# A change to a kernel

A Trainium2 kernel in raw Bass. Each change is traced through the code before it is run; then its result is given, and at the end why.

## The inputs

From the reference program:

~~~python
kernel_name = 'mk_gnn_preln_d1_gnn_r8_d11a39'
_drawn_inputs = setup_inputs
def setup_inputs(seed: int=0):
    np.random.seed(seed)
    _w = jnp.asarray
    def _rec_inputs():
        import jax
        import jax.numpy as jnp
        _gk = jax.random.key(seed)
        x = -0.0005121 + 1.001 * jax.random.normal(jax.random.fold_in(_gk, 1), (6250, 64), jnp.float32)
        src = jax.random.randint(jax.random.fold_in(_gk, 2), (200000,), 0, 6250, jnp.int32)
        dst = jax.random.randint(jax.random.fold_in(_gk, 3), (200000,), 0, 6250, jnp.int32)
        _o = jnp.argsort(dst, stable=True)
        src = src[_o]
        dst = dst[_o]
        edge_type_16 = jax.random.randint(jax.random.fold_in(_gk, 12), (200000,), 0, 16, jnp.int32)
        return (x, src, dst, edge_type_16)
    x, src, dst, edge_type_16 = _rec_inputs()
    def _L0_gnn_setup():
        import jax, jax.numpy as jnp
        import numpy as np
        N_NODES = 6250
        N_EDGES = 100000
        D_IN = 64
        D_OUT = 64
        NUM_RELS = 16
        key = jax.random.key(seed)
        k1, k2, k3, k4, k5 = jax.random.split(key, 5)
        feat = jax.random.normal(k1, (N_NODES, D_IN), dtype=jnp.float32)
        weight = jax.random.normal(k2, (NUM_RELS, D_IN, D_OUT), dtype=jnp.float32) * 0.05
        src = jax.random.randint(k3, (N_EDGES,), 0, N_NODES, dtype=jnp.int32)
        dst = jax.random.randint(k4, (N_EDGES,), 0, N_NODES, dtype=jnp.int32)
        etypes = jax.random.randint(k5, (N_EDGES,), 0, NUM_RELS, dtype=jnp.int32)
        return {'feat': feat, 'weight': weight, 'src': src, 'dst': dst, 'etypes': etypes}
    _L0_gnn_all = _L0_gnn_setup()
    _L0_gnn_in = {k: v for k, v in _L0_gnn_all.items() if k in ('weight',)}
    del _L0_gnn_all
    return {'x': x, 'src': src, 'dst': dst, 'edge_type_16': edge_type_16, 'L0_gnn_weight': _L0_gnn_in['weight']}
def setup_inputs(seed=0):
    import zlib
    import numpy as np
    out = dict(_drawn_inputs(seed))
    spreads = {}
    factors = {}
    for name, (base, spread) in spreads.items():
        noise = np.random.default_rng([zlib.crc32(name.encode()), seed]).standard_normal(out[name].shape)
        drawn = base * np.exp(spread * noise) if base else spread * noise
        out[name] = jnp.asarray(drawn.astype(out[name].dtype))
    for name, factor in factors.items():
        out[name] = (out[name] * factor).astype(out[name].dtype)
    return out
~~~

## The kernel

This version passes the check below. Parts that the changes do not touch are left out, as marked.

~~~python
import itertools
from contextlib import ExitStack
import numpy as np
import concourse.bass as bass
import concourse.mybir as mybir
F32 = mybir.dt.float32
F16 = mybir.dt.float16
BF16 = mybir.dt.bfloat16
I32 = mybir.dt.int32
ALU = mybir.AluOpType
ACT = mybir.ActivationFunctionType
AX = mybir.AxisListType.X
P = 128
EPS = 1e-5
BANK = 512
def spread(t, n):
    return t.rearrange("p (m o) -> p m o", o=1).to_broadcast([t.shape[0], t.shape[1], n])
def repeat(t, n):
    return t.rearrange("p (o m) -> p o m", o=1).to_broadcast([t.shape[0], n, t.shape[1]])
def gnn_program(nc, x, src, dst, etype, weight, out):
    N, D = x.shape
    E = src.shape[0]
    R = weight.shape[0]
    NT = -(-N // P)
    NLAST = N - (NT - 1) * P
# ... lines 26 to 36 stand in the diff
    S_END = NS * SEDGE
    PJ, PW, PRING, PHOTS = 6, 32, 8, 6
    PEDGE = PJ * P
    NP = -(-(E - S_END) // PEDGE)
    PREST = E - S_END - (NP - 1) * PEDGE
    PFIRST = (PEDGE - PREST) // P
    PSKIP = PEDGE - PREST - PFIRST * P
    tiles_of = lambda m: range(PFIRST if m == NP - 1 else 0, PJ)
    rows_of = lambda m, j: slice(PSKIP if m == NP - 1 and j == PFIRST else 0, P)
    BCR = 2
    PAIRS = -(-NT // 2)
    TRING = 3
    NFULL = N // NT
    NODD = N - NFULL * NT
# ... lines 51 to 80 stand in the diff
        return (k - 1) // 5 + 1 if k < T_PIECES and (k - 1) % 5 == 0 and (k - 1) // 5 + 1 < PAIRS else None
    def product(k):
        i = (k - 1) // 5
# ... lines 84 to 86 left out
    EREM = E - (ET - 1) * P
    EB = -(-ET // P)
    GST = 8
# ... lines 90 to 94 left out
    PALL = sum(len(tiles_of(m)) for m in range(NP))
    before = lambda m: m * PJ
    marks, starts, now = [], [], 0.0
    for i, (n, c) in enumerate(STREAM):
        if c == 0:
            starts.append(now)
        now += 0.1
# ... lines 102 to 108 stand in the diff
            for b in banks_of(last_n, last_c):
# ... lines 110 to 116 stand in the diff
        if n >= 2 and n % 2 == 0 and c == weigh_at[n]:
# ... lines 118 to 129 stand in the diff
    batches = [[m for m in range(NP) if batch[m] == k] for k in range(NPR // 2 + 1)]
    adds_of = lambda k: GR * (k >= 1) + len(batches[k])
    added_by = lambda k: sum(adds_of(i) for i in range(k + 1))
    def target_bank(k):
        return ps[(7, 5)[k % 2]]
# ... lines 135 to 141 stand in the diff
        return max((v for v in range(max(0, u - 3), u) if gather_bank(v) == gather_bank(u)), default=-1)
    table = nc.dram_tensor("table", [NT * P * R, D], F32).ap()
    rel_dram = nc.dram_tensor("rel_dram", [NPR * SQ, P], F16).ap()
    ctx = ExitStack()
    sb = lambda name, shape, dt=F32: ctx.enter_context(nc.sbuf_tensor(name, shape, dt))
    sem = lambda name: ctx.enter_context(nc.semaphore(name))
    with ctx:
        x_sb = sb("x_sb", [P, NT, D])
        h_sb = sb("h_sb", [P, NT, D])
        res = h_sb
        parts = sb("parts", [P, NT, ROW], BF16)
        w_cat = sb("w_cat", [P, R, D])
        ident = sb("ident", [P, P])
# ... lines 155 to 165 stand in the diff
        iota_key = sb("iota_key", [P, R * SW], F16)
        iota_slot = sb("iota_slot", [P, P], F16)
        iota_range = sb("iota_range", [P, SQ], F16)
        iota_win = sb("iota_win", [P, PW])
        node_id = sb("node_id", [P, SK])
        tri = sb("tri", [P, P], F16)
        ones = sb("ones", [P, P], F16)
# ... lines 173 to 175 left out
        excess = sb("excess", [P, 3])
# ... lines 177 to 188 left out
        at = 0
# ... lines 190 to 199 left out
        g_nat = {name: u1[:, i * EB * P:(i + 1) * EB * P] for i, name in enumerate(("src", "typ", "dst", "row", "dstf"))}
# ... lines 201 to 207 left out
        agg = u2[:, a0:a0 + GR * KEYS].rearrange("p (s c) -> p s c", s=GR)
        a0 += GR * KEYS
        slot_hot = u2[:, a0:a0 + PT * CAP // 2].bitcast(F16).rearrange("p (c z) -> p c z", z=CAP)
# ... lines 211 to 219 left out
        ps = [ctx.enter_context(nc.psum_tensor(f"ps{i}", [P, BANK], F32)) for i in range(8)]
# ... lines 221 to 223 left out
        s_w, s_wc = sem("s_w"), sem("s_wc")
        s_id, s_const, s_acc0 = sem("s_id"), sem("s_const"), sem("s_acc0")
        s_src_s, s_typ_s, s_dst_s, s_src_p, s_typ_p, s_dst_p = (
            sem(f"s_{n}") for n in ("src_s", "typ_s", "dst_s", "src_p", "typ_p", "dst_p"))
        s_ln, s_cent, s_sq0, s_sq, s_var, s_std, s_h = (sem(f"s_{n}") for n in ("ln", "cent", "sq0", "sq", "var", "std", "h"))
        s_ix, s_base_s, s_base_p, s_row_s, s_row_p = (sem(f"s_{n}") for n in ("ix", "base_s", "base_p", "row_s", "row_p"))
        s_nat_q, s_nat_k, s_nat_p, s_turn_s, s_turned_s = (sem(f"s_{n}") for n in ("nat_q", "nat_k", "nat_p", "turn_s", "turned_s"))
        s_excess, s_excessT, s_flag = sem("s_excess"), sem("s_excessT"), sem("s_flag")
        s_rest, s_mid, s_split = sem("s_rest"), sem("s_mid"), sem("s_split")
        s_tpc, s_tev = sem("s_tpc"), sem("s_tev")
        s_tw = [sem(f"s_tw{k}") for k in range(TRING)]
        s_ranges, s_ranked, s_slots, s_vals, s_z, s_zev, s_relT, s_relrow = (
# ... lines 236 to 241 stand in the diff
        s_hotp, s_sump, s_mid_fl = sem("s_hotp"), sem("s_sump"), sem("s_mid_fl")
        s_over = sem("s_over")
        s_done, s_oT, s_half, s_res = sem("s_done"), sem("s_oT"), sem("s_half"), sem("s_res")
        s_out = [sem("s_out_sp"), sem("s_out_act")]
        s_gpad, s_gld, s_gprep, s_gT, s_gE = (sem(f"s_{n}") for n in ("gpad", "gld", "gprep", "gT", "gE"))
        s_gix, s_goh, s_gmm, s_gadd = (sem(f"s_{n}") for n in ("gix", "goh", "gmm", "gadd"))
        s_gg = [sem(f"s_gg{k}") for k in range(GST)]
# ... lines 249 to 339 left out
        def _(pool):
# ... lines 341 to 358 left out
            for c in (1, 2):
                a, b = CH[c]
                pool.wait_ge(s_cent, c + 1)
                pool.tensor_tensor(squares[:, a:b, :], centred[:, a:b, :], centred[:, a:b, :], ALU.mult).then_inc(s_sq, 1)
            for c in (0, 1):
                a, b = CH[c]
                pool.wait_ge(s_rest, c + 1)
                pool.tensor_copy(parts[:, a:b, D:2 * D], centred[:, a:b, :]).then_inc(s_mid, 1)
                pool.wait_ge(s_mid, c + 1)
                pool.tensor_tensor(parts[:, a:b, 2 * D:], centred[:, a:b, :], parts[:, a:b, D:2 * D], ALU.subtract).then_inc(s_split, 1)
            pool.wait_ge(s_split, 2)
            pool.wait_ge(s_rest, 4)
            for k in range(8):
                width = (NT * P + PW) // 8
                pool.memset(accT[:, k * width:(k + 1) * width], 0.0).then_inc(s_acc0, 1)
# ... lines 374 to 391 stand in the diff
                    pool.memset(g_nat[name][:, :], 0.0).then_inc(s_gpad, 1)
                pool.wait_ge(s_gE, len(gbanks))
                def gather(s, tiles):
                    pool.wait_ge(s_gix, s + 1)
                    pool.nop(nofuse=True)
                    for k in range(tiles):
                        rows = EREM if tiles < GST and k == tiles - 1 else P
                        pool.indirect_dma_start(
                            out=g_msg[0:rows, k, :], out_offset=None, in_=table,
                            in_offset=bass.IndirectOffsetOnAxis(ap=g_idx[0:rows, k:k + 1], axis=0),
# ... lines 402 to 407 left out
        def _(act):
# ... lines 409 to 411 left out
            for arr, name, s in ((src, "src_p", s_src_p), (etype, "typ_p", s_typ_p), (dst, "dst_p", s_dst_p)):
                there = arr[S_END:S_END + (NP - 1) * PEDGE].rearrange("(s f) -> s f", s=NP - 1)
                for low, high in ((0, PEVEN), (PEVEN, NP - 1)):
                    act.dma_start(nat[name][low:high, :].bitcast(I32), there[low:high, :]).then_inc(s, 16)
                act.dma_start(nat[name][NP - 1:NP, :].bitcast(I32), arr[E - PEDGE:E].rearrange("(s f) -> s f", s=1)).then_inc(s, 16)
# ... lines 417 to 421 left out
                act.wait_ge(s_var, c + 1)
                act.activation(stat_std[:, a:b], stat_var[:, a:b], ACT.Sqrt).then_inc(s_std, 1)
            def take_turned(n):
# ... lines 425 to 431 stand in the diff
                if k >= T_PIECES:
                    r = k - T_PIECES
                    there, a, b = (row_idx, key_p)[r // 2], r % 2 * (PJ // 2), (PJ // 2, PJ)[r % 2]
                    act.copy(there[:, a:b, :], piece_bank(k)[:, 0:(b - a) * NP].rearrange("p (j s) -> p j s", s=NP)).then_inc(s_tev, 1)
                elif turns(k) is not None:
                    i = turns(k)
                    act.copy(hT[0:D * blocks_of(i), i % 2, :], piece_bank(k)[0:D * blocks_of(i), 0:P]).then_inc(s_tev, 1)
                else:
                    i, j = product(k)
                    n = blocks_of(i)
                    if j == 0 and i >= TRING:
                        act.wait_ge(s_tw[i % TRING], 16 * (i // TRING))
                    half, t = j // n, j % n
# ... lines 445 to 451 stand in the diff
                if g >= 3:
                    act.wait_ge(s_khot, (g - 2) * SQ)
                    act.wait_ge(s_relT, g - 2)
                act.copy(z_sb[:, g % 3, :, :].rearrange("p v q -> p (v q)"), ps[6][:, 0:2 * SQ]).then_inc(s_zev, 1)
            def take_rel(g):
                act.wait_ge(s_relT, g + 1)
# ... lines 458 to 463 stand in the diff
                for j in range(5):
                    take_piece(1 + 5 * i + j)
# ... lines 466 to 478 left out
            def take_messages(n, c):
                for b in banks_of(n, c):
                    u = n * GB + b
                    act.wait_ge(s_gat, u + 1)
                    if u >= MB:
                        last_n, last_b = divmod(u - MB, GB)
                        act.wait_ge(s_agg, last_n * SQ + min(2 * last_b + 2, SQ))
                    width = min(2, SQ - 2 * b)
                    act.copy(msg_s[:, u % MB, 0:width, :].rearrange("p q c -> p (q c)"),
                             ps[gather_bank(u)][:, 0:width * ROW]).then_inc(s_gev, 1)
            def take_sums(n):
                act.wait_ge(s_agg, (n + 1) * SQ)
                g = n // 2
                if g >= 1:
                    act.wait_ge(s_fl, g)
                for a in range(2):
# ... lines 495 to 510 stand in the diff
                    act.wait_ge(s_gT, n + 1)
                    act.copy(g_row[:, a * P:b * P], ps[n % 4][:, 0:(b - a) * P])
                    act.copy(g_key[:, a * P:b * P], ps[4 + n % 4][:, 0:(b - a) * P]).then_inc(s_gE, 1)
# ... lines 514 to 516 left out
        def _(dve):
            steps = [0]
            def step(ins):
                steps[0] += 1
                ins.then_inc(s_ix, 1)
                dve.wait_ge(s_ix, steps[0])
# ... lines 523 to 569 left out
            dve.tensor_scalar(base_s[0:NS, :], min_s[0:NS, :], 0.0, float(N), ALU.max, ALU.min).then_inc(s_base_s, 1)
# ... lines 571 to 573 left out
            dve.scalar_tensor_tensor(dst_s, typ_s.bitcast(I32), float(SW), dst_s, ALU.mult, ALU.add).then_inc(s_nat_k, 1)
            def gathered_indices():
                src_p, typ_p, dst_p = (nat[n][0:NP, :] for n in ("src_p", "typ_p", "dst_p"))
                dve.wait_ge(s_dst_p, 48)
                dve.tensor_reduce(min_p[0:NP, :], dst_p.bitcast(I32), AX, ALU.min)
                step(dve.tensor_reduce(max_p[0:NP, :], dst_p.bitcast(I32), AX, ALU.max))
                dve.tensor_scalar(base_p[0:NP, :], min_p[0:NP, :], 0.0, float(N), ALU.max, ALU.min).then_inc(s_base_p, 1)
# ... lines 581 to 587 stand in the diff
                if g == 0:
                    dve.wait_ge(s_const, 8)
                    dve.wait_ge(s_turned_s, 2)
# ... lines 591 to 615 stand in the diff
            sort_ranges(0)
            variance(1)
            variance(2)
# ... lines 619 to 625 stand in the diff
            split(2)
            a, b = CH[2]
# ... lines 628 to 634 stand in the diff
                dve.wait_ge(s_bc[b], 16 * (n // BCR + 1))
                if part >= HRING:
                    last_n, last_c = divmod(part - HRING, len(HCH))
                    dve.wait_ge(s_gat, GB * last_n + -(-HCH[last_c][1] // 2))
                for k in range(SK):
                    there = min(high, (NT - k + SK - 1) // SK)
                    last = dve.tensor_scalar(hot[:, part % HRING, k, 0:(there - low) * P], bc[:, b, low * P:there * P],
                                             node_id[:, k:k + 1], None, ALU.is_equal)
                last.then_inc(s_hot, 1)
            def key_hots(n, low, high):
                dve.wait_ge(s_zev, n + 1)
                for q in range(low, high):
                    v = n * SQ + q
                    if v >= KR:
                        dve.wait_ge(s_agg, v - KR + 1)
                    dve.tensor_scalar(khot[:, v % KR, :], iota_key[:, :], z_sb[:, n % 3, 1, q:q + 1], None, ALU.is_equal).then_inc(s_khot, 1)
# ... lines 651 to 659 left out
            def add_sums(k):
# ... lines 661 to 670 left out
                _, bases = nc.values_load_multi_w_load_instructions(
# ... lines 672 to 674 left out
                if batches[k]:
                    dve.wait_ge(s_sump, batches[k][-1] + 1)
                for i, base in enumerate(bases):
                    add(slice(0, P), base, SW, slice(i * SW, (i + 1) * SW))
                if batches[k]:
                    if batches[k][0] == 0:
                        dve.wait_ge(s_row_p, 16)
                    _, bases = nc.values_load_multi_w_load_instructions(
                        base_row[0:1, NS + batches[k][0]:NS + batches[k][-1] + 1], engines=[dve.engine], min_val=0, max_val=N,
                        skip_runtime_bounds_check_because="the bases are clamped to it where they are made")
                    for m, base in zip(batches[k], bases):
# ... lines 686 to 723 stand in the diff
                    step(dve.tensor_reduce(flag[:, :], ps[6][0:1, 0:P], AX, ALU.max))
                    dve.tensor_scalar(flag_int[:, :], flag[:, :], 0.0, None, ALU.max).then_inc(s_flag, 1)
            def last_sums(dve):
                before_last = added[0]
                add_sums(NPR // 2 - 1)
                add_sums(NPR // 2)
                all_added, added[0] = added[0], before_last
                return all_added
            def general(dve):
                dve.wait_ge(s_add, last_sums(dve))
# ... lines 734 to 740 stand in the diff
                    dve.tensor_copy(g_idx[:, :], g_row[:, bass.ts(s, GST)]).then_inc(s_gix, 1)
                    for w in range(NT):
                        u = s * NT + w
                        step_key = spread(g_key[:, bass.ts(s, GST)], P)
                        dve.scalar_tensor_tensor(g_hot[:, :, :], step_key, float(-w * P), repeat(iota_slot[:, :], GST),
                                                 ALU.add, ALU.is_equal).then_inc(s_goh, 1)
                        dve.wait_ge(s_gmm, u + 1)
                        here = accT[0:D, w * P:(w + 1) * P]
                        dve.tensor_tensor(here, here, ps[0][0:D, 0:P], ALU.add).then_inc(s_gadd, 1)
# ... lines 750 to 752 left out
            for g, (a, b) in enumerate(out_groups):
                dve.wait_ge(s_oT, g + 1)
                for half in range(2):
                    for i in range(a, b, OB // 2):
# ... lines 757 to 761 left out
                        last = dve.tensor_tensor(res[:, i:i + n, :], bank[:, :, half, :], other, ALU.add)
# ... lines 763 to 766 left out
        def _(pe):
            pe.wait_ge(s_id, 2)
            pe.wait_ge(s_wc, 1)
            def piece(k):
# ... lines 771 to 781 left out
                elif turns(k) is not None:
# ... lines 783 to 787 left out
                    last = pe.transpose(bank[0:n * D, 0:P], h_sb[:, 2 * i:2 * i + n, :].rearrange("p t d -> p (t d)"), ident[:, :])
                else:
# ... lines 790 to 793 left out
                    last = pe.matmul(bank[:, :], hT[t * D:(t + 1) * D, i % 2, :],
                                     w_cat[t * D:(t + 1) * D, half * R // 2:(half + 1) * R // 2, :].rearrange("i r o -> i (r o)"),
                                     start=True, stop=True)
                last.then_inc(s_tpc, 1)
            def turn_s(n):
# ... lines 799 to 801 left out
                for j in range(a, b):
                    last = pe.transpose(ps[6 + n % 2][:, (j - a) * NS:(j - a + 1) * NS],
                                        nat[name][0:NS, j * P:(j + 1) * P], ident[0:NS, 0:NS])
                last.then_inc(s_turn_s, 1)
# ... lines 806 to 811 stand in the diff
                    pe.wait_ge(s_turned_s, 6)
                    pe.wait_ge(s_const, 8)
# ... lines 814 to 819 stand in the diff
                for j in range(SJ - 1):
                    n = SJ - 1 - j
                    earlier = of[:, :, j:j + 1, :].to_broadcast([P, 2, n, SQ])
                    last = pe.matmul(to[:, :, j + 1:, :], ones[:, :], earlier, start=False, stop=j == SJ - 2)
                last.then_inc(s_ranked, 1)
            def sort_permute(g):
                pe.wait_ge(s_slots, g + 1)
                pe.wait_ge(s_vals, g + 1)
                for j in range(SJ):
                    for a in range(2):
# ... lines 830 to 835 stand in the diff
            piece(0)
            for i in range(EARLY):
# ... lines 838 to 847 left out
                if i == 3:
                    sort_ranks(0)
# ... lines 850 to 857 stand in the diff
                    pe.wait_ge(s_tev, PIECES)
                for q in ranges_of(n, c):
                    u = n * GB + q // 2
                    part = len(HCH) * n + (q >= HCH[1][0])
                    at = q - HCH[part % 2][0]
# ... lines 863 to 872 left out
                    for t in blocks:
                        last = pe.matmul(there, hot[:, part % HRING, t - q * SK, at * P:(at + 1) * P], parts[:, t, :],
# ... lines 875 to 877 left out
            def sum_sorted(n, c):
                if n >= 1 and c == 0:
                    pe.wait_ge(s_aev, 2 * n)
                def sums(q, part, half):
                    u, v = n * GB + q // 2, n * SQ + q
                    for a in range(2):
                        rows = slice(a * CAP, (a + 1) * CAP)
                        last = pe.matmul(ps[3 + a][half * D:(half + 1) * D, :], msg_s[rows, u % MB, q % 2, part * D:(part + 1) * D],
# ... lines 886 to 888 left out
                for b in banks_of(n, c):
                    both = range(2 * b, min(2 * b + 2, SQ))
                    pe.wait_ge(s_gev, n * GB + b + 1)
# ... lines 892 to 895 left out
                    for q in both:
                        sums(q, 2, q % 2).then_inc(s_agg, 1)
            def weigh(g):
                k = g + 1
# ... lines 900 to 911 stand in the diff
                pe.wait_ge(s_gp[m % PRING], 16 * fetched(m))
                if added_by(batch[m] - 2) > 0:
                    pe.wait_ge(s_add, added_by(batch[m] - 2))
                tiles = tiles_of(m)
                for j in tiles:
                    rows, half = rows_of(m, j), j % 2
                    last = pe.matmul(target_bank(batch[m])[half * D:(half + 1) * D, sum_place(m)], msg_p[rows, m % PRING, j, :],
                                     hot_p[rows, m % PHOTS, j, :], start=j < tiles[0] + 2, stop=j >= PJ - 2)
                last.then_inc(s_sump, 1)
# ... lines 921 to 939 stand in the diff
                    weigh(n // 2 - 1)
                if n == NPR - 2 and c == 1:
                    turn_excess()
            sum_sorted(*STREAM[-1])
            weigh(NGR - 1)
            def general(pe):
                pe.wait_ge(s_gprep, 1)
                for n, (a, b) in enumerate(gbanks):
                    for name, bank in (("row", ps[n % 4]), ("dstf", ps[4 + n % 4])):
                        for k in range(a, b):
                            last = pe.transpose(bank[:, (k - a) * P:(k - a + 1) * P], g_nat[name][:, k * P:(k + 1) * P], ident[:, :])
                    last.then_inc(s_gT, 1)
                pe.wait_ge(s_gE, len(gbanks))
                def supertile(s, tiles):
# ... lines 954 to 956 left out
                    with pe.Fori(0, NT) as w:
                        pe.wait_ge(s_goh, s * NT + w + 1)
                        for k in range(tiles):
                            rows = EREM if tiles < GST and k == tiles - 1 else P
# ... lines 961 to 987 left out
~~~

## The check

Each version is built for the chip and then run in the instruction-level simulator with its race detector on. The run must end, and the outputs must be finite and agree with the reference within bounds. A version can fail by a data race, a semaphore race, a deadlock, NaN or inf, wrong values, a read of memory that it has not written, or a refusal by the build. The simulator fills memory that was never written with NaN and refuses most reads of bytes that still belong to an earlier tile.

## Change 1, to the kernel above

~~~diff
--- before.py
+++ after.py
@@ -26,11 +26,12 @@
     ROW = 3 * D
     RD = R * D
     assert 2 * D == P and RD == 2 * BANK
-    NS, SJ, SQ, SK, SW, GR = 128, 7, 25, 2, 32, 4
+    NS, SJ, SQ, SK, SW, GR = 128, 7, 17, 3, 32, 4
     CAP = P // 2
+    XC = P // GR
     NPR, PT = NS // 2, 2 * SJ
     NGR = NS // GR
-    KR, HCH, GB, MB = 28, ((0, 13), (13, SQ)), -(-SQ // 2), 9
+    KR, HCH, GB, MB = 22, ((0, 9), (9, SQ)), -(-SQ // 2), 9
     HPART, HRING = max(high - low for low, high in HCH), 3
     SEDGE = SJ * P
     KEYS = R * SW
@@ -51,30 +52,32 @@
     EVEN, PEVEN = NFULL // 16 * 16, (NP - 1) // 16 * 16
     assert NS % GR == 0 and SQ * SK >= NT and NP <= P and NS <= P and NFULL == P - 1 and PSKIP in (0, 32, 64, 96)
     ROUND = 1.5 * 2.0 ** 23
-    EARLY, SLOTS = 13, 35
+    EARLY, SLOTS = 16, 50
     T_PIECES = 1 + 5 * (PAIRS - 1) + 2 * (NT - 2 * (PAIRS - 1))
     PIECES = T_PIECES + 4
     E_PIECES = 1 + 5 * EARLY
     T_PAIRS = -(-(PIECES - E_PIECES) // SLOTS)
-    CHUNKS = [((0, 2), (2, 4), (4, 6), (6, 8), (8, 10), (10, 12), (12, GB)) if n < T_PAIRS else
-              ((0, 3), (3, 6), (6, 9), (9, 11), (11, GB)) for n in range(NPR)]
+    CHUNKS = [((0, 2), (2, 4), (4, 6), (6, 8), (8, GB)) if n < T_PAIRS else ((0, 3), (3, 6), (6, GB)) for n in range(NPR)]
     STREAM = [(n, c) for n in range(NPR) for c in range(len(CHUNKS[n]))]
-    weigh_at = [2 if n >= T_PAIRS else 4 for n in range(NPR)]
-    sum_at = (0, 0, 3, 4)
-    def sort_pair(n, c, ahead, first, table, rest):
+    weigh_at = [1 if n >= T_PAIRS else 4 for n in range(NPR)]
+    sum_at = (0, 0, 1, 2)
+    def sort_pair(n, c, ahead, first, rest):
         if n == 0:
             return first.get(c)
-        return n + ahead if n + ahead < NPR and c == (table if n < T_PAIRS else rest) else None
-    permuted = lambda n, c: sort_pair(n, c, 2, {0: 1, 3: 2}, 1, 0)
-    turned = lambda n, c: sort_pair(n, c, 2, {1: 1, 4: 2}, 3, 1)
-    ranked = lambda n, c: sort_pair(n, c, 3, {2: 2, 5: 3}, 5, 2)
+        return n + ahead if n + ahead < NPR and c == rest else None
+    permuted = lambda n, c: sort_pair(n, c, 2, {0: 1, 2: 2}, 0)
+    turned = lambda n, c: sort_pair(n, c, 2, {1: 1, 3: 2}, 1)
+    spilled = lambda n, c: sort_pair(n, c, 2, {4: 2}, 2)
+    ranked = lambda n, c: sort_pair(n, c, 3, {4: 3}, 2)
+    spilled_late = lambda n, c: 1 if (n, c) == (0, 1) else None
+    ranked_early = lambda n, c: 2 if (n, c) == (0, 2) else None
     def banks_of(n, c):
         return range(*CHUNKS[n][c])
     def ranges_of(n, c):
         a, b = CHUNKS[n][c]
         return range(2 * a, min(2 * b, SQ))
     def pieces(n, c, some):
-        return [k for k in (E_PIECES + SLOTS * n + 5 * c + r for r in some) if n < T_PAIRS and k < PIECES]
+        return [k for k in (E_PIECES + SLOTS * n + 10 * c + r for r in some) if n < T_PAIRS and k < PIECES]
     def turns(k):
         if k == 0:
             return 0
@@ -102,7 +105,7 @@
         for b in banks_of(n, c):
             now += 0.082 * SK * min(2, SQ - 2 * b)
             marks.append((now, "gat", n * GB + b + 1))
-        now += 0.5 * len(pieces(n, c, range(5)))
+        now += 0.5 * len(pieces(n, c, range(10)))
         if i:
             now += 0.14
             last_n, last_c = STREAM[i - 1]
@@ -110,7 +113,7 @@
                 now += 0.214 * (3 if 2 * b + 1 < SQ else 2)
                 marks.append((now, "agg", last_n * SQ + min(2 * b + 2, SQ)))
         now += 0.72 * (c == 0 and n > T_PAIRS)
-        for us, job, which in ((0.32, permuted, "z"), (0.13, turned, "relT"), (0.7, ranked, "ranked")):
+        for us, job, which in ((0.32, permuted, "z"), (0.43, turned, "relT"), (0.3, spilled, "xz"), (0.6, ranked, "ranked")):
             if job(n, c) is not None:
                 now += us
                 marks.append((now, which, job(n, c) + 1))
@@ -118,12 +121,22 @@
             marks += [(now + 0.95, "mid", n // 2), (now + 1.9, "fl", n // 2)]
             now += 1.9
     starts.append(now)
-    FIRST, LAST, LANDED = starts[T_PAIRS] - 6.0, now - 24.0, 5.0
-    def fetch_time(tile):
-        return FIRST + (LAST - FIRST) * tile / PALL
-    def fetch_mark(tile):
-        return max(mark for mark in marks if mark[0] <= fetch_time(tile))[1:]
-    place = [min(n for n in range(NPR) if starts[n] >= fetch_time(before(m) + len(tiles_of(m))) + LANDED or n == NPR - 1)
+    FIRST, LAST, LANDED, LEAST = starts[T_PAIRS] - 6.0, now - 24.0, 5.0, 1.1
+    marks.sort()
+    FETCHES = PALL + NGR
+    fetches, tile_time = [], []
+    due = 0.0
+    for i in range(FETCHES):
+        at = FIRST + (LAST - FIRST) * i / FETCHES
+        four = i - len(tile_time)
+        spills = four < NGR and starts[2 * four + 1] <= at or len(tile_time) == PALL
+        at = max(at, starts[2 * four + 1]) if spills else at
+        mark = min((mark for mark in marks if mark[0] >= due), default=marks[-1], key=lambda mark: abs(mark[0] - at))
+        due = mark[0] + LEAST
+        fetches.append((mark, four if spills else None))
+        if not spills:
+            tile_time.append(at)
+    place = [min(n for n in range(NPR) if starts[n] >= tile_time[before(m) + len(tiles_of(m)) - 1] + 1.4 + LANDED or n == NPR - 1)
              for m in range(NP)]
     sums_in = [[m for m in range(NP) if place[m] == n] for n in range(NPR)]
     batch = [place[m] // 2 for m in range(NP)]
@@ -135,7 +148,7 @@
     def sum_place(m):
         at = GR * SW + batches[batch[m]].index(m) * PW
         return slice(at, at + PW)
-    assert GR * SW + max(len(ms) for ms in batches) * PW <= BANK and max(len(ms) for ms in sums_in) <= len(sum_at)
+    assert GR == 4 and GR * SW + max(len(ms) for ms in batches) * PW <= BANK and max(len(ms) for ms in sums_in) <= len(sum_at)
     def gather_bank(u):
         return u % 2 if u < T_PAIRS * GB else (u - T_PAIRS * GB) % 3
     def gather_before(u):
@@ -155,11 +168,20 @@
         hT = sb("hT", [P, 2, P])
         row_idx = sb("row_idx", [P, PJ, NP], I32)
         key_p = sb("key_p", [P, PJ, NP])
-        qid_t = sb("qid_t", [P, NS, SJ], F16)
-        vals = sb("vals", [P, NS, SJ, 2], F16)
+        vals = sb("vals", [P, NS, SJ, 4], F16)
         ranges = sb("ranges", [P, PT, SQ], F16)
         ranks = sb("ranks", [P, PT, SQ])
-        rank = sb("rank", [P, NPR, PT])
+        rank = sb("rank", [P, PT])
+        spill_mask = sb("spill_mask", [P, PT], F16)
+        spill_rank = sb("spill_rank", [P, NPR, PT])
+        spill_hot = sb("spill_hot", [P, PT, XC], F16)
+        spill_z = sb("spill_z", [P, 2, 4])
+        spill_coef = sb("spill_coef", [P, 2, 4])
+        spill_terms = sb("spill_terms", [P, 2, 4])
+        spill_sum = sb("spill_sum", [P, 2])
+        spill_row = sb("spill_row", [P, 2], I32)
+        msg_x = sb("msg_x", [P, 2, D])
+        win_x = sb("win_x", [P, 2, SW])
         spreadv = sb("spreadv", [P, PT, 2, SQ], F16)
         z_sb = sb("z_sb", [P, 3, 2, SQ])
         rel_row = sb("rel_row", [SQ, 2, P], F16)
@@ -236,6 +258,8 @@
             sem(f"s_{n}") for n in ("ranges", "ranked", "slots", "vals", "z", "zev", "relT", "relrow"))
         s_rel = [sem(f"s_rel{k}") for k in range(2)]
         s_bc = [sem(f"s_bc{k}") for k in range(BCR)]
+        s_mask, s_srank, s_shot, s_xz, s_xzev, s_xwin = (sem(f"s_{n}") for n in ("mask", "srank", "shot", "xz", "xzev", "xwin"))
+        s_gx = [sem(f"s_gx{k}") for k in range(2)]
         s_hot, s_khot, s_gat, s_gev, s_agg, s_aev, s_fl, s_add = (
             sem(f"s_{n}") for n in ("hot", "khot", "gat", "gev", "agg", "aev", "fl", "add"))
         s_gp = [sem(f"s_gp{k}") for k in range(PRING)]
@@ -374,18 +398,36 @@
             for k in range(TRING):
                 pool.wait_ge(s_tw[k], 16 * t_writes(k))
             pool.wait_ge(s_tev, PIECES)
-            done = {"gat": s_gat, "agg": s_agg, "z": s_z, "relT": s_relT, "ranked": s_ranked, "mid": s_mid_fl, "fl": s_fl}
+            done = {"gat": s_gat, "agg": s_agg, "z": s_z, "relT": s_relT, "ranked": s_ranked, "mid": s_mid_fl, "fl": s_fl,
+                    "xz": s_xz}
+            def fetch_at_mark():
+                (_, which, count), x = fetches.pop(0)
+                pool.wait_ge(done[which], count)
+                return x
+            def fetch_spilled():
+                w = fetch_at_mark()
+                b = w % 2
+                pool.wait_ge(s_xwin, w + 1)
+                if w >= 2:
+                    pool.wait_ge(s_fl, w - 1)
+                pool.indirect_dma_start(
+                    out=msg_x[:, b, :], out_offset=None, in_=table,
+                    in_offset=bass.IndirectOffsetOnAxis(ap=spill_row[:, b:b + 1], axis=0),
+                ).then_inc(s_gx[b], 16)
             for m in range(NP):
                 b = m % PRING
                 if m >= PRING:
                     pool.wait_ge(s_sump, m - PRING + 1)
                 for j in tiles_of(m):
-                    which, count = fetch_mark(before(m) + j - tiles_of(m)[0])
-                    pool.wait_ge(done[which], count)
+                    while fetches[0][1] is not None:
+                        fetch_spilled()
+                    fetch_at_mark()
                     pool.indirect_dma_start(
                         out=msg_p[:, b, j, :], out_offset=None, in_=table,
                         in_offset=bass.IndirectOffsetOnAxis(ap=row_idx[:, j, m:m + 1], axis=0),
                     ).then_inc(s_gp[b], 16)
+            while fetches:
+                fetch_spilled()
             def general(pool):
                 pool.wait_ge(s_over, 1)
                 for name in ("src", "typ", "dst"):
@@ -425,7 +467,7 @@
                 which, a, b = n // 2, n % 2 * 4, (4, SJ)[n % 2]
                 act.wait_ge(s_turn_s, n + 1)
                 seen = ps[6 + n % 2][:, 0:(b - a) * NS].rearrange("p (j s) -> p s j", s=NS)
-                to = qid_t[:, :, a:b] if which == 0 else vals[:, :, a:b, which - 1]
+                to = vals[:, :, a:b, (0, 1, 3)[which]]
                 act.copy(to, seen).then_inc(s_turned_s, 1)
             def take_piece(k):
                 act.wait_ge(s_tpc, k + 1)
@@ -445,7 +487,7 @@
                     act.copy(t_out[:, i % TRING, t, half * BANK:(half + 1) * BANK], piece_bank(k)[:, :]).then_inc(s_tev, 1)
                     if j == 2 * n - 1:
                         act.wait_ge(s_tev, k + 1)
-                        rows = table[:, :].rearrange("(p t r) d -> p t (r d)", t=NT, r=R)[:, 2 * i:2 * i + n, :]
+                        rows = table[:, :].rearrange("(t p r) d -> p t (r d)", t=NT, r=R)[:, 2 * i:2 * i + n, :]
                         act.dma_start(rows, t_out[:, i % TRING, 0:n, :]).then_inc(s_tw[i % TRING], 16)
             def take_z(g):
                 act.wait_ge(s_z, g + 1)
@@ -458,6 +500,12 @@
                 if g >= 2:
                     act.wait_ge(s_rel[g % 2], 16 * (g // 2))
                 act.copy(rel_row[:, g % 2, :], ps[6][0:SQ, 0:P]).then_inc(s_relrow, 1)
+            def take_spilled(g):
+                act.wait_ge(s_xz, g + 1)
+                w = g // 2
+                if w >= 2:
+                    act.wait_ge(s_xwin, w - 1)
+                act.copy(spill_z[:, w % 2, :], ps[6][:, 480:484]).then_inc(s_xzev, 1)
             take_std(0)
             take_piece(0)
             for i in range(EARLY):
@@ -495,16 +543,20 @@
                     act.copy(agg[:, n % 2 * 2 + a, :], ps[3 + a][:, :]).then_inc(s_aev, 1)
             for n, c in STREAM:
                 take_messages(n, c)
-                for k in pieces(n, c, (0, 1, 2)):
+                for k in pieces(n, c, range(6)):
                     take_piece(k)
+                if turned(n, c):
+                    take_rel(turned(n, c))
+                if spilled(n, c) and spilled(n, c) % 2 == 1:
+                    take_spilled(spilled(n, c))
                 if c == 0 and n >= 1:
                     take_sums(n - 1)
-                for k in pieces(n, c, (3, 4)):
+                for k in pieces(n, c, range(6, 10)):
                     take_piece(k)
                 if permuted(n, c):
                     take_z(permuted(n, c))
-                if turned(n, c):
-                    take_rel(turned(n, c))
+                if spilled_late(n, c):
+                    take_spilled(spilled_late(n, c))
             take_sums(NPR - 1)
             def general(act):
                 for n, (a, b) in enumerate(gbanks):
@@ -581,7 +633,10 @@
                 dve.scalar_tensor_tensor(excess[0:NP, 1:2], max_p[0:NP, :], float(1 - PW), min_p[0:NP, :], ALU.add, ALU.subtract)
                 dve.wait_ge(s_src_p, 48)
                 dve.wait_ge(s_typ_p, 48)
-                dve.scalar_tensor_tensor(typ_p, src_p.bitcast(I32), float(R), typ_p.bitcast(I32), ALU.mult, ALU.add)
+                step(dve.scalar_tensor_tensor(typ_p, src_p.bitcast(I32), float(P * R), typ_p.bitcast(I32), ALU.mult, ALU.add))
+                step(dve.tensor_scalar(src_p, src_p.bitcast(I32), float(NT // 2), 1.0 / NT, ALU.subtract, ALU.mult))
+                step(dve.tensor_scalar(src_p, src_p, ROUND, ROUND, ALU.add, ALU.subtract))
+                dve.scalar_tensor_tensor(typ_p, src_p, float(R - NT * P * R), typ_p, ALU.mult, ALU.add)
                 step(dve.tensor_scalar(dst_p, dst_p.bitcast(I32), min_p[0:NP, :], None, ALU.subtract))
                 dve.nop(nofuse=True).then_inc(s_nat_p, 1)
             def sort_ranges(g):
@@ -591,25 +646,47 @@
                 else:
                     dve.wait_ge(s_vals, g)
                     dve.wait_ge(s_ranked, g)
-                qids = qid_t[:, 2 * g:2 * g + 2, :].rearrange("p s j -> p (s j)")
-                dve.tensor_tensor(ranges[:, :, :], spread(qids, SQ), repeat(iota_range[:, :], PT), ALU.is_equal).then_inc(s_ranges, 1)
+                qids = vals[:, 2 * g:2 * g + 2, :, 0:1].rearrange("p s j v -> p (s j) v").to_broadcast([P, PT, SQ])
+                dve.tensor_tensor(ranges[:, :, :], qids, repeat(iota_range[:, :], PT), ALU.is_equal).then_inc(s_ranges, 1)
             def sort_slots(g):
                 dve.wait_ge(s_ranked, g + 1)
                 dve.wait_ge(s_ranges, g + 1)
                 step(dve.tensor_tensor(ranks[:, :, :], ps[6][:, 0:PT * SQ].rearrange("p (c q) -> p c q", q=SQ), ranges[:, :, :],
                                        ALU.mult))
-                step(dve.tensor_reduce(rank[:, g, :], ranks[:, :, :], AX, ALU.add))
+                step(dve.tensor_reduce(rank[:, :], ranks[:, :, :], AX, ALU.add))
                 if g >= 1:
                     dve.wait_ge(s_z, g)
-                dve.tensor_tensor(slot_hot[:, :, :], repeat(iota_slot[:, 0:CAP], PT), spread(rank[:, g, :], CAP),
+                    dve.wait_ge(s_srank, g)
+                dve.tensor_tensor(slot_hot[:, :, :], repeat(iota_slot[:, 0:CAP], PT), spread(rank[:, :], CAP),
                                   ALU.is_equal).then_inc(s_slots, 1)
+                dve.tensor_scalar(spill_mask[:, :], rank[:, :], float(CAP), None, ALU.is_ge).then_inc(s_mask, 1)
+            def sort_spilled(g):
+                dve.wait_ge(s_srank, g + 1)
+                dve.wait_ge(s_mask, g + 1)
+                step(dve.scalar_tensor_tensor(spill_rank[:, g, :], ps[6][:, 448:448 + PT], 1.0, spill_mask[:, :], ALU.add, ALU.mult))
+                if g >= 1:
+                    dve.wait_ge(s_xz, g)
+                dve.tensor_tensor(spill_hot[:, :, :], repeat(iota_slot[:, 1:XC + 1], PT), spread(spill_rank[:, g, :], XC),
+                                  ALU.is_equal).then_inc(s_shot, 1)
+            def spilled_rows(w):
+                b = w % 2
+                dve.wait_ge(s_xzev, w + 1)
+                z = spill_z[:, b, :].rearrange("p (o v) -> p o v", o=1).to_broadcast([P, 2, 4])
+                step(dve.tensor_tensor(spill_terms[:, :, :], z, spill_coef[:, :, :], ALU.mult))
+                if w >= 2:
+                    dve.wait_ge(s_gx[b], 16 * (w // 2))
+                    dve.wait_ge(s_fl, w - 1)
+                step(dve.tensor_reduce(spill_sum[:, :], spill_terms[:, :, :], AX, ALU.add))
+                dve.tensor_copy(spill_row[:, b:b + 1], spill_sum[:, 0:1])
+                step(dve.tensor_scalar(win_x[:, b, :], iota_win[:, :], spill_sum[:, 1:2], -1.0, ALU.subtract, ALU.is_equal))
+                dve.nop(nofuse=True).then_inc(s_xwin, 1)
             def sort_values(g):
                 if g == 0:
                     dve.wait_ge(s_turned_s, 6)
                 else:
                     dve.wait_ge(s_z, g)
                 each = ranges[:, :, :].rearrange("p c (o q) -> p c o q", o=1).to_broadcast([P, PT, 2, SQ])
-                mine = vals[:, 2 * g:2 * g + 2, :, :].rearrange("p s j (v o) -> p (s j) v o", o=1)
+                mine = vals[:, 2 * g:2 * g + 2, :, 1::2].rearrange("p s j (v o) -> p (s j) v o", o=1)
                 dve.tensor_tensor(spreadv[:, :, :, :], each, mine.to_broadcast([P, PT, 2, SQ]), ALU.mult).then_inc(s_vals, 1)
             centre(1)
             centre(2)
@@ -619,7 +696,15 @@
             sort_slots(0)
             sort_values(0)
             sort_ranges(1)
+            relation = vals[:, :, :, 2:3].rearrange("p s j v -> p (s j v)")
+            step(dve.tensor_scalar(relation, vals[:, :, :, 3:4].rearrange("p s j v -> p (s j v)"), (SW + 1) / 2, 1.0 / SW,
+                                   ALU.subtract, ALU.mult))
+            dve.tensor_scalar(relation, relation, ROUND, ROUND, ALU.add, ALU.subtract)
+            for i, coefs in enumerate(((SK * P * R, R, 1, 0), (0, 0, -SW, 1))):
+                for v, coef in enumerate(coefs):
+                    last = dve.memset(spill_coef[:, i, v:v + 1], float(coef))
             split(0)
+            sort_spilled(0)
             normalise(1)
             normalise(2)
             split(1)
@@ -628,7 +713,7 @@
             dve.wait_ge(s_rest, 3)
             step(dve.tensor_copy(parts[:, a:b, D:2 * D], centred[:, a:b, :]))
             dve.tensor_tensor(parts[:, a:b, 2 * D:], centred[:, a:b, :], parts[:, a:b, D:2 * D], ALU.subtract).then_inc(s_rest, 1)
-            KFIRST = 13
+            KEYS_AT = (0, 5, 11, SQ)
             added = [0]
             def source_hots(n, c):
                 b, part, (low, high) = n % BCR, len(HCH) * n + c, HCH[c]
@@ -686,38 +771,46 @@
                         add(slice(0 if len(tiles_of(m)) > 1 else tiles_of(m)[0] % 2 * D, P), base, PW, sum_place(m))
             dve.wait_ge(s_turn_s, 6)
             source_hots(0, 0)
+            key_hots(0, 0, 6)
             source_hots(0, 1)
-            key_hots(0, 0, 6)
             sort_slots(1)
             sort_values(1)
             sort_ranges(2)
-            key_hots(0, 6, 16)
+            key_hots(0, 6, SQ)
+            sort_spilled(1)
+            spilled_rows(0)
             sort_slots(2)
             sort_values(2)
             sort_ranges(3)
-            key_hots(0, 16, SQ)
+            gathered_indices()
             for n in range(NPR):
-                if n + 1 < NPR:
+                ahead, sorting = n + 1 < NPR, n >= 1 and n + 2 < NPR
+                if sorting:
+                    sort_slots(n + 2)
+                    sort_values(n + 2)
+                    if n + 3 < NPR:
+                        sort_ranges(n + 3)
+                if ahead:
                     source_hots(n + 1, 0)
                 if n % 2 == 0 and n >= 4:
                     add_sums(n // 2 - 1)
-                if n + 1 < NPR:
-                    key_hots(n + 1, 0, KFIRST)
-                if n + 3 < NPR:
-                    sort_slots(n + 3)
-                    sort_values(n + 3)
-                if n + 4 < NPR:
-                    sort_ranges(n + 4)
-                for m in sums_in[n + 1] if n + 1 < NPR else ():
+                if ahead:
+                    key_hots(n + 1, KEYS_AT[0], KEYS_AT[1])
+                if n + 2 < NPR:
+                    sort_spilled(n + 2)
+                if ahead:
+                    source_hots(n + 1, 1)
+                for m in sums_in[n + 1] if ahead else ():
                     gathered_hots(m)
-                if n + 1 < NPR:
-                    source_hots(n + 1, 1)
-                    key_hots(n + 1, KFIRST, SQ)
-                if n == 0:
-                    gathered_indices()
-                if n == NPR - 4:
-                    step(dve.tensor_reduce(excess[:, 2:3], rank[:, :, :].rearrange("p n c -> p (n c)"), AX, ALU.max))
-                    step(dve.tensor_scalar(excess[:, 2:3], excess[:, 2:3], float(1 - CAP), None, ALU.add))
+                if ahead:
+                    key_hots(n + 1, KEYS_AT[1], KEYS_AT[2])
+                if n % 2 == 1 and n + 2 < NPR:
+                    spilled_rows((n + 1) // 2)
+                if ahead:
+                    key_hots(n + 1, KEYS_AT[2], KEYS_AT[3])
+                if n == NPR - 3:
+                    step(dve.tensor_reduce(excess[:, 2:3], spill_rank[:, :, :].rearrange("p n c -> p (n c)"), AX, ALU.max))
+                    step(dve.tensor_scalar(excess[:, 2:3], excess[:, 2:3], float(-XC), None, ALU.add))
                     dve.tensor_reduce(excess_max[:, :], excess[:, :], AX, ALU.max).then_inc(s_excess, 1)
                 if n == NPR - 2:
                     dve.wait_ge(s_excessT, 1)
@@ -734,7 +827,11 @@
                 step(dve.memset(accT[:, :], 0.0))
                 dve.nop(nofuse=True).then_inc(s_over, 1)
                 dve.wait_ge(s_gld, 16 * 9)
-                dve.scalar_tensor_tensor(g_nat["row"], g_nat["src"].bitcast(I32), float(R), g_nat["typ"].bitcast(I32), ALU.mult, ALU.add)
+                step(dve.scalar_tensor_tensor(g_nat["row"], g_nat["src"].bitcast(I32), float(P * R), g_nat["typ"].bitcast(I32),
+                                              ALU.mult, ALU.add))
+                step(dve.tensor_scalar(g_nat["src"], g_nat["src"].bitcast(I32), float(NT // 2), 1.0 / NT, ALU.subtract, ALU.mult))
+                step(dve.tensor_scalar(g_nat["src"], g_nat["src"], ROUND, ROUND, ALU.add, ALU.subtract))
+                step(dve.scalar_tensor_tensor(g_nat["row"], g_nat["src"], float(R - NT * P * R), g_nat["row"], ALU.mult, ALU.add))
                 dve.tensor_copy(g_nat["dstf"], g_nat["dst"].bitcast(I32)).then_inc(s_gprep, 1)
                 dve.wait_ge(s_gE, len(gbanks))
                 with dve.Fori(0, GS + 1) as s:
@@ -806,6 +903,7 @@
             def turn_excess():
                 pe.wait_ge(s_excess, 1)
                 pe.wait_ge(s_relrow, NPR)
+                pe.wait_ge(s_xzev, NGR)
                 pe.transpose(ps[6][0:1, 0:P], excess_max[:, :], ident[:, :]).then_inc(s_excessT, 1)
             def sort_ranks(g):
                 if g == 0:
@@ -814,6 +912,8 @@
                 pe.wait_ge(s_ranges, g + 1)
                 if g >= 1:
                     pe.wait_ge(s_relrow, g)
+                if g >= 2:
+                    pe.wait_ge(s_xzev, g // 2)
                 pe.matmul(ps[6][:, 0:PT * SQ], tri[:, :], ranges[:, :, :].rearrange("p c q -> p (c q)"), start=True, stop=False)
                 to = ps[6][:, 0:PT * SQ].rearrange("p (s j q) -> p s j q", s=2, j=SJ)
                 of = ranges[:, :, :].rearrange("p (s j) q -> p s j q", j=SJ)
@@ -830,6 +930,28 @@
                         last = pe.matmul(ps[6][a * CAP:(a + 1) * CAP, 0:2 * SQ], slot_hot[:, a * SJ + j, :],
                                          spreadv[:, a * SJ + j, :, :].rearrange("p v q -> p (v q)"), start=j == 0, stop=j == SJ - 1)
                 last.then_inc(s_z, 1)
+            def rank_spilled(g):
+                pe.wait_ge(s_zev, g + 1)
+                pe.wait_ge(s_mask, g + 1)
+                pe.matmul(ps[6][:, 448:448 + PT], tri[:, :], spill_mask[:, :], start=True, stop=False)
+                to = ps[6][:, 448:448 + PT].rearrange("p (s j) -> p s j", j=SJ)
+                of = spill_mask[:, :].rearrange("p (s j) -> p s j", j=SJ)
+                for j in range(SJ - 1):
+                    n = SJ - 1 - j
+                    last = pe.matmul(to[:, :, j + 1:], ones[:, :], of[:, :, j:j + 1].to_broadcast([P, 2, n]), start=False,
+                                     stop=j == SJ - 2)
+                last.then_inc(s_srank, 1)
+            def permute_spilled(g):
+                pe.wait_ge(s_shot, g + 1)
+                pe.wait_ge(s_relrow, g + 1)
+                if g >= 2:
+                    pe.wait_ge(s_xzev, g // 2)
+                for j in range(SJ):
+                    for a in range(2):
+                        at = (g % 2 * 2 + a) * XC
+                        last = pe.matmul(ps[6][at:at + XC, 480:484], spill_hot[:, a * SJ + j, :], vals[:, 2 * g + a, j, :],
+                                         start=j == 0, stop=j == SJ - 1)
+                last.then_inc(s_xz, 1)
             def sort_turn(g):
                 pe.wait_ge(s_zev, g + 1)
                 pe.transpose(ps[6][0:SQ, 0:P], z_sb[:, g % 3, 0, :], ident[:, :]).then_inc(s_relT, 1)
@@ -850,8 +972,11 @@
                 if i == 5:
                     sort_permute(0)
                 if i == 6:
+                    rank_spilled(0)
                     sort_turn(0)
-                if i == 7:
+                if i == 8:
+                    permute_spilled(0)
+                if i == 9:
                     sort_ranks(1)
             def gather(n, c):
                 if n == T_PAIRS and c == 0:
@@ -900,12 +1025,18 @@
                 pe.wait_ge(s_aev, (g + 1) * GR)
                 if added_by(k - 2) > 0:
                     pe.wait_ge(s_add, added_by(k - 2))
+                pe.wait_ge(s_gx[g % 2], 16 * (g // 2 + 1))
+                pe.wait_ge(s_xwin, g + 1)
                 for r in range(R):
                     half, first = r % 2, r < 2
                     last = pe.matmul(target_bank(k)[half * D:(half + 1) * D, 0:GR * SW], w_cat[:, r, :], agg[:, :, r * SW:(r + 1) * SW],
                                      start=first, stop=r >= R - 2)
                     if r == R // 2 - 1:
                         last.then_inc(s_mid_fl, 1)
+                        for i in range(GR):
+                            rows = slice(i * XC, (i + 1) * XC)
+                            pe.matmul(target_bank(k)[0:D, i * SW:(i + 1) * SW], msg_x[rows, g % 2, :], win_x[rows, g % 2, :],
+                                      start=False, stop=False)
                 last.then_inc(s_fl, 1)
             def sum_gathered(m):
                 pe.wait_ge(s_hotp, m + 1)
@@ -921,19 +1052,26 @@
             pe.wait_ge(s_tev, E_PIECES)
             for i, (n, c) in enumerate(STREAM):
                 gather(n, c)
-                for k in pieces(n, c, (0, 1, 2)):
+                for k in pieces(n, c, range(6)):
                     piece(k)
+                if turned(n, c):
+                    rank_spilled(turned(n, c))
+                    sort_turn(turned(n, c))
+                if spilled(n, c):
+                    permute_spilled(spilled(n, c))
+                if ranked_early(n, c):
+                    sort_ranks(ranked_early(n, c))
                 if i:
                     sum_sorted(*STREAM[i - 1])
-                for k in pieces(n, c, (3, 4)):
+                for k in pieces(n, c, range(6, 10)):
                     piece(k)
                 for m, at in zip(sums_in[n], sum_at):
                     if c == at:
                         sum_gathered(m)
                 if permuted(n, c):
                     sort_permute(permuted(n, c))
-                if turned(n, c):
-                    sort_turn(turned(n, c))
+                if spilled_late(n, c):
+                    permute_spilled(spilled_late(n, c))
                 if ranked(n, c):
                     sort_ranks(ranked(n, c))
                 if n >= 2 and n % 2 == 0 and c == weigh_at[n]:
~~~

### Trace

1. Hunks in order.
 - Geometry: SQ 25→17, SK 2→3, KR 22, HCH ((0,9),(9,17)), GB 9, XC 32.
 - Schedule: EARLY, SLOTS, CHUNKS, `weigh_at`, `sum_at`, new jobs `spilled`, `ranked_early`.
 - Cost model: the turned job costs 0.43, spilled 0.3, ranked 0.6.
 - `fetches` is built with LEAST = 1.1.
 - Buffers: `qid_t` is merged into `vals`[...,4]; spill_* buffers, `msg_x`, `win_x` are new. Semaphores s_mask, s_srank, s_shot, s_xz, s_xzev, s_xwin, s_gx are new.
 - Pool: `fetch_at_mark`, `fetch_spilled`.
 - ACT: `take_spilled` reads ps[6] columns 480:484; the table layout becomes (t p r).
 - DVE: new row arithmetic, `sort_spilled`, `spilled_rows`, reordered main loop.
 - PE: `rank_spilled` (ps[6] 448:462), `permute_spilled` (480:484), spill matmuls in `weigh`.

2. Constants. NT = 49, PAIRS = 25, T_PIECES = 1+120+2 = 123, PIECES = 127, E_PIECES = 81, T_PAIRS = ceil(46/50) = 1. Pair 0 has 5 chunks, every later pair 3. `ranges` covers 14*17 = 238 columns, so 448:462 and 480:484 are disjoint from it within the bank of 512.

3. Are the row numbers exact? Row = src*2048 + typ + p*(16 − 100352). The largest src term is 12.8 million, under 2^24. p = round((src−24)/49) stays within ±24/49 of an integer. The result is t*2048 + p*16 + typ, which matches "(t p r) d". Exact.

4. Relation from the key: `win_x` compares iota_win − sum with −1, so the slot part is 1-based. (key − 16.5)/32 lies within ±0.485 of the type, in steps of 1/64, which fp16 holds below 16. An empty slot gives row 0 and an all-zero window, hence no contribution.

5. Accumulation in ps[6]. `permute_spilled` writes 32 partitions at (g%2*2+a)*32, one quadrant each, with start at j == 0. A later `sort_ranks` start clears bits, not data, and its columns do not reach 480. Pair g's values survive until the odd g is taken; `sort_ranks` waits `s_xzev, g // 2`. In `weigh` the spill matmuls use start=False after r=0 has set the bits of that half. Sound.

6. Do DVE and PE touch ps[6] together? `rank_spilled(g)` increments s_srank and `sort_turn(g)` follows at once, waiting only on `s_zev`. `sort_spilled(g)` reads ps[6][:, 448:462] after s_srank. Nothing orders that read against the transpose into ps[6][0:SQ, 0:P], nor against `take_rel`'s ACT read. The bytes are disjoint, but the Trainium skill's PSUM page says two engines in one bank and quadrant collide whatever the address. A real hazard, dependent on timing and on whether the detector compares banks.

7. Start-up order. DVE `sort_slots(1)` needs s_ranked 2, s_z 1, s_srank 1, all from the early loop (i = 5, 6, 9). `sort_spilled(1)` needs s_srank 2, from PE (0,1); `permute_spilled(1)` later in (0,1) needs s_shot 2; `spilled_rows(0)` needs s_xzev 1 from ACT (0,1). `sort_ranks(2)` at (0,2) needs relrow 2 and xzev 1. `key_hots(2, 11, 17)` needs s_agg up to 29 = 17+12, given by sum_sorted(1,1) in (1,2). No cycle here.

8. The Pool schedule. `weigh(w)` sits at pair 2w+2, chunk 1, and now waits `pe.wait_ge(s_gx[g % 2], 16 * (g // 2 + 1))`. Pool reaches fetch w only after every earlier entry's mark. Can a mark lie after weigh(w)? The list must be computed.
 Spacing: PALL = 667, so FETCHES = 699. A pair lasts 0.3 + 4.18 (gather) + 0.42 + 5.56 (agg) + 0.72 + 1.65 = 12.84, plus 1.9 in even pairs: mean 13.8. LAST − FIRST ≈ 63*13.8 − 18 ≈ 850, so entries are wanted every 1.22, about 22.7 per two pairs.

9. Marks obtainable. Each entry takes a mark with `mark[0] >= due` and `due = mark[0] + LEAST`. Marks in an odd pair, from its start: 0.59, 1.08, 1.58, 2.36, 3.00, 3.43, 4.47, 5.06, 5.55, 6.04, 6.83, 7.47, 8.11, 8.54, 9.13, 9.62, 9.87, 10.65, 11.29, 11.94, 12.24, 12.84. Taking the earliest allowed each time: 0.59, 2.36, 4.47, 6.04, 7.47, 9.13, 10.65, 11.94, then the next pair. That is 8 entries. An even pair, with mid and fl, gives about 9. So roughly 17 per two pairs against 22.7 wanted: the chosen marks fall behind `at`, and once behind, the minimum by distance is always the first allowed mark.

10. Does anything correct the lag? `spills` and `tile_time` use `at`, not mark[0], so position in the list and `place` follow ideal time while waits follow the lagging mark. The lag grows by about 9 per two pairs. The slack of spill w, from starts[2w+1] to weigh(w), is about 12.8+8.5 = 21. It is exhausted near w = 3. About 160 final entries would even have only `marks[-1]`, the end of the stream.

11. Followed to the stop: by w about 3 or 4, Pool waits for an s_gat, s_agg or s_fl value that PE raises only after weigh(w). PE is in order and sits in weigh(w) on s_gx, which only that fetch raises. `sum_gathered` has the same shape: its place allows only 1.4+5.0 plus rounding up to a pair start, so `s_gp` may block PE even sooner. Each side waits on the other.

12. Weighing. The lag follows from printed constants on every schedule and ends in a cycle between Pool and PE. The ps[6] overlap of step 6 would come earlier if the detector treats the bank as the unit and the accesses meet, but that is only possible. The forecast is a hang a few pairs into the stream, with a bank conflict second.

Verdict before the run: it deadlocks (chance of passing: 12 in 100).

### Result

The version failed with a data race.

~~~text
PsumBankConflict: PSUM bank conflict (core 0): DVE READ(ps6) and the earlier PE WRITE(ps6) both use PSUM bank 6, partitions 0-31, and nothing orders them: the earlier instruction is PE instruction #86 and engine DVE is only synchronized with PE instructions through #85.
Prior Instruction I-14101 :  PE Matmult wait:S[s_zev]>=1 out=[dt.float32@ps6_set:[[512, 17], [1, 128]]] in=[dt.float32@ident_set:[[128, 128], [1, 128]], dt.float32@z_sb_set:[[102, 128], [1, 17]]] start_tensor_calc=True stop_tensor_calc=True is_transpose=True tile_size=(128, 32) tile_position=(0, 0)  update:S[s_relT]++1
Current Instruction I-6495 : DVE TensorScalarPtr wait:S[s_mask]>=1 out=[dt.float32@spill_rank_set:[[896, 128], [1, 14]]] in=[dt.float32@ps6_set+448:[[512, 128], [1, 14]], 1, dt.float16@spill_mask_set:[[14, 128], [1, 14]]] op0=AluOpType.add reverse0=False op1=AluOpType.mult reverse1=False apply_transpose=False is_tensor_scalar_addr=False is_scalar_tensor_tensor=True is_tensor_tensor_scan=False negate_second_output=False  update:S[s_ix]++1
~~~

## Trying a fix

Step 6 already found the reported fault: the transpose waiting on `s_zev` >= 1 is `sort_turn(0)`, and the DVE read at `ps6_set+448` is `sort_spilled(0)`. The read must finish before the transpose, as `s_shot` can say. Steps 8 to 11 show another, hidden: 1.1 between marks leaves about 17 fetches per two pairs against 22.7.

~~~diff
--- before.py
+++ after.py
@@ -122,5 +122,5 @@
             now += 1.9
     starts.append(now)
-    FIRST, LAST, LANDED, LEAST = starts[T_PAIRS] - 6.0, now - 24.0, 5.0, 1.1
+    FIRST, LAST, LANDED, LEAST = starts[T_PAIRS] - 6.0, now - 24.0, 5.0, 0.6
     marks.sort()
     FETCHES = PALL + NGR
@@ -955,4 +955,5 @@
             def sort_turn(g):
                 pe.wait_ge(s_zev, g + 1)
+                pe.wait_ge(s_shot, g + 1)
                 pe.transpose(ps[6][0:SQ, 0:P], z_sb[:, g % 3, 0, :], ident[:, :]).then_inc(s_relT, 1)
             piece(0)
~~~

The read precedes the increment of `s_shot`, so neither the transpose nor the copy in `take_rel` can meet it. The inputs of `sort_spilled(n + 2)` come from PE work before `sort_turn(n + 2)`, so the new wait should close no cycle. With 0.6 an odd pair offers about 15 marks where about 11 are wanted, so the lag stays bounded. Unprinted lines and other users of bank 6 may still hide a fault. Chance of passing: 62 in 100.

The patched version failed with a data race.

~~~text
PsumBankConflict: PSUM bank conflict (core 0): PE WRITE(ps5) and the earlier PE WRITE(ps5) both use PSUM bank 5, partitions 0-31, and nothing orders them: the earlier instruction is PE instruction #746 and engine PE is only synchronized with PE instructions through #700. PSUM collision: two Tensor Engine matmuls from different row tiles (stationary operands at SBUF partitions 0 and 32, tiling mode 32x64) write the same PSUM bank quadrant (partitions 0-63 and 0-63) without ordering. The PE array runs different row tiles of one tiling mode concurrently; on trn2 this is NRT error 1004 (PSUM_COLLISION) at 4 or more fp32 columns per matmul and silently wrong sums at 1-2 columns. Order the two with a semaphore wait, or put them on different banks. (neuron-cc's scheduler fences such pairs, in a pass concourse does not run; Tile serializes the accesses to each PSUM bank.)
[cut]
~~~

### A second try, on top of the first

The run shows the conflict on `ps6` gone and another that it hid. PE instruction #746 and a later one both write `ps5`, from stationary operands at partitions 0 and 32 in mode 32x64. These are `msg_x[rows, g % 2, :]` for i = 0 and i = 1 in `weigh`: XC = 32 gives each four its own row tile, D = 64 gives the output 64 partitions, and `target_bank(1)` is `ps[5]`. Disjoint columns do not help: the Trainium skill's PSUM page names two row tiles in one bank and quadrant as a collision. Change 1 adds that loop. Tiles 64 and 96 repeat the slip. A repair can let each of the four finish before the next, by a semaphore on the matmul itself and a wait on PE. Separate banks would need additions outside the accumulation. The message is cut after its first paragraph.

~~~diff
--- before.py
+++ after.py
@@ -261,4 +261,5 @@
         s_mask, s_srank, s_shot, s_xz, s_xzev, s_xwin = (sem(f"s_{n}") for n in ("mask", "srank", "shot", "xz", "xzev", "xwin"))
         s_gx = [sem(f"s_gx{k}") for k in range(2)]
+        s_xsum = sem("s_xsum")
         s_hot, s_khot, s_gat, s_gev, s_agg, s_aev, s_fl, s_add = (
             sem(f"s_{n}") for n in ("hot", "khot", "gat", "gev", "agg", "aev", "fl", "add"))
@@ -1038,5 +1039,6 @@
                             rows = slice(i * XC, (i + 1) * XC)
                             pe.matmul(target_bank(k)[0:D, i * SW:(i + 1) * SW], msg_x[rows, g % 2, :], win_x[rows, g % 2, :],
-                                      start=False, stop=False)
+                                      start=False, stop=False).then_inc(s_xsum, 1)
+                            pe.wait_ge(s_xsum, GR * g + i + 1)
                 last.then_inc(s_fl, 1)
             def sum_gathered(m):
~~~

Each spill matmul raises `s_xsum` on completion and PE waits for GR * g + i + 1 before the next, so no two row tiles are in flight together, and the count reaches 128 over 32 weighings. The wait depends only on the matmul in front of it, so it adds no cycle. A fault further down the stream, in the fetch order or in the values, may still be hidden. Chance of passing: 66 in 100.

The patched version passed the check.

The run confirms that the check finds no conflict in bank 6 or between the spill matmuls; the patched version was not run on a chip. The patch cures both faults by real order and gives up overlap there. The wait after the fourth spill matmul is more than the four need. LEAST at 0.6 takes back part of the planned spacing between marks, and no run tested 1.1 without the races, so the hang is not proven.

## Why change 1 failed

Two rules decide, both in the Trainium skill's PSUM page. Two engines in one bank and 32-partition quadrant need order whatever the address. Two TensorE writes from different row tiles of one tiling mode into one bank and quadrant need it too, disjoint columns or not, and queue order is not enough.

In the kernel before the change the printed DVE read of bank 6 for sorting came in `sort_slots`, and `sort_permute` waited on `s_slots` after it. The printed matmuls of `weigh` took all the rows of `w_cat`, so that bank saw no pair of row tiles from them, and `sum_sorted` gives each half of the rows its own bank, `ps[3 + a]`.

A chip can be harmed by either: the page gives `PSUM_COLLISION`, status 1004, with wrong data when two engines meet and the same error for row tiles at 4 or more fp32 columns. The spill matmuls write 32 columns each.

The trace in hindsight. Step 6 found the exact pair and rule. Step 12 went wrong by ranking it as "only possible", behind the hang. The check names unordered accesses, whether or not they meet in time, and `s_srank` precedes the transpose on every schedule. The pair also sits at g = 0, ahead of the stream in which steps 8 to 11 place the hang.

Step 5 called the spill matmuls in `weigh` "Sound". It weighed the written-bits only; `rows = slice(i * XC, (i + 1) * XC)` puts the four in different row tiles of one bank, which the second message reports.

The recount of steps 8 and 9 holds (667 tiles, 699 fetches, about 12.8 per odd pair, about 17 marks per two pairs), and so does a lag of that order. "About 160 final entries" in step 10 agrees: 17 per two pairs over 63 pairs is about 536 of the 699. The hang itself was never seen. A race stopped the failing version first, and the patched version ran to the end with LEAST at 0.6, so no run shows whether 1.1 would have hung.

To carry over. When a new read shares a PSUM bank with other work, check every access of another engine to that bank and quadrant, above all what the producing engine issues after the increment waited on. If nothing orders such an access before or after the read, it is an unordered conflict, even at disjoint columns. Check TensorE against itself too: matmuls from different row tiles of one tiling mode need a wait or an explicit drain between them when they write one bank and quadrant.
